# A change to a kernel

A Trainium2 kernel in raw Bass. Each change is traced through the code before it is run; then its result is given, and at the end why.

## The inputs

From the reference program:

~~~python
kernel_name = 'mk_adaln_d1_jaxref_r8_3dc76e'
~~~

The reference program's inputs, by name, type and shape:

~~~text
L0_attn_x: float32 [4, 512, 128]
L0_attn_Wq: float32 [128, 128]
L0_attn_bq: float32 [128]
L0_attn_Wk: float32 [128, 128]
L0_attn_bk: float32 [128]
L0_attn_Wv: float32 [128, 128]
L0_attn_bv: float32 [128]
L0_ffn_ln_w: float32 [128]
L0_ffn_ln_b: float32 [128]
L0_ffn_router_w: float32 [128, 8]
L0_ffn_gate_w: float32 [8, 128, 256]
L0_ffn_up_w: float32 [8, 128, 256]
L0_ffn_down_w: float32 [8, 256, 128]
L0_ffn_sh_gate: float32 [128, 256]
L0_ffn_sh_up: float32 [128, 256]
L0_ffn_sh_down: float32 [256, 128]
L0_c: float32 [4, 128]
L0_wmod: float32 [128, 768]
~~~

## The kernel

This version passes the check below. Parts that the changes do not touch are left out, as marked.

~~~python
from contextlib import ExitStack
import concourse.bass as bass
from concourse import mybir
F32 = mybir.dt.float32
BF16 = mybir.dt.bfloat16
F32R = mybir.dt.float32r
I32 = mybir.dt.int32
ALU = mybir.AluOpType
ACT = mybir.ActivationFunctionType
AX_X = mybir.AxisListType.X
P = 128
B = 4
L = 512
H = 128
T = L // P
NT = B * T
E = 8
I = 256
IC = I // P
NS = NT + E - 1
ZW = 2 * H + 2
REGION = B * L + P
SPARE = E + NS - NT
EPS = 1e-5
LOWEST = -3.3895313892515355e38
RSQRT_MAGIC = float(0x5F3759DF)
ROUND_P = 1.5 * (1 << 23) * P
class Steps:
    def __init__(self, eng, sem):
        self.eng, self.sem, self.count = eng, sem, 0
    def then(self, instruction):
        instruction.then_inc(self.sem, 1)
        self.count += 1
    def done(self):
        self.eng.wait_ge(self.sem, self.count)
    def chain(self, instruction):
        self.then(instruction)
        self.done()
def adaln_block(nc, x, vecs, bv, wmod, wqkv, router_w, w_gu, w_down, sh_gu, sh_down, out):
    regions = nc.dram_tensor("regions", [E * REGION + (SPARE - E) * P, ZW], F32).ap()
    mod_dram = nc.dram_tensor("mod_dram", [B, 5 * H], F32).ap()
    ctx = ExitStack()
    with ctx:
        def sb(name, shape, dt=F32):
            return ctx.enter_context(nc.sbuf_tensor(name, shape, dt))
        def bank(name):
            return ctx.enter_context(nc.psum_tensor(name, [P, 512], F32))
        def sem(name):
            return ctx.enter_context(nc.semaphore(name))
        xs = sb("xs", [P, NT, H])
# ... lines 51 to 56 left out
        w_gu_hi = sb("w_gu_hi", [P, E * 2 * I], F32R)
        w_gu_lo = sb("w_gu_lo", [P, E * 2 * I], F32R)
# ... lines 59 to 76 left out
        cols = sb("cols", [P, 8])
# ... lines 78 to 106 left out
        st2 = sb("st2", [P, NT, 6])
        mv2 = sb("mv2", [P, NT, 2])
# ... lines 109 to 132 left out
        rank_of = sb("rank_of", [P, NT, E])
# ... lines 134 to 144 left out
        slot_exp_i = sb("slot_exp_i", [P, NS], I32)
        slot_row_i = sb("slot_row_i", [P, NS], I32)
        sh_silu = sb("sh_silu", [P, 2, L])
        sh_hid = sb("sh_hid", [P, 4, L])
        xsT = sb("xsT", [P, 2, P])
        xs_hi = sb("xs_hi", [P, 2, P], F32R)
        xs_lo = sb("xs_lo", [P, 2, P], F32R)
        sl_hidT = sb("sl_hidT", [P, 2, IC, P])
        y_sl = w_gu_sb[:, 0:NS * H].rearrange("p (s h) -> p s h", s=NS)
        sl_silu = w_gu_sb[:, NS * H:NS * H + 2 * I].rearrange("p (k i) -> p k i", k=2)
        sl_hid = w_gu_sb[:, NS * H + 2 * I:NS * H + 4 * I].rearrange("p (k i) -> p k i", k=2)
        S = [bank("S0"), bank("S1")]
        PT = [bank("PT0"), bank("PT1")]
        O = [bank("O0"), bank("O1")]
        M = [bank("M0"), bank("M1")]
# ... lines 160 to 162 left out
        ld_gu, ld_down = sem("ld_gu"), sem("ld_down")
# ... lines 164 to 175 left out
        pT_up, pT_done, o_up, x1_done = sem("pT_up"), sem("pT_done"), sem("o_up"), sem("x1_done")
        xres_done, inv_done = sem("xres_done"), sem("inv_done")
        st2_done, mv2_done, h2u_done, h2_done = sem("st2_done"), sem("mv2_done"), sem("h2u_done"), sem("h2_done")
        st3_done, mv3_done, z_done, w_done = sem("st3_done"), sem("mv3_done"), sem("z_done"), sem("w_done")
        gh2_done, xb_done = sem("gh2_done"), sem("xb_done")
        zT_up, xfT_done, xf_split, lg_up, lg_done = sem("zT_up"), sem("xfT_done"), sem("xf_split"), sem("lg_up"), sem("lg_done")
        xf_hi_done, w_hi_done, w_lo_done, sh_hi_done, sh_lo_done = (sem(n) for n in ("xf_hi_done", "w_hi_done", "w_lo_done", "sh_hi_done", "sh_lo_done"))
        top_done, tanh_done, hot_done, seen_done = sem("top_done"), sem("tanh_done"), sem("hot_done"), sem("seen_done")
        total_done, rank_up, rank_read, place_done = sem("total_done"), sem("rank_up"), sem("rank_read"), sem("place_done")
        placed, padded, dummy_stored = sem("placed"), sem("padded"), sem("dummy_stored")
        behind_done, sexp_done, srow_done = sem("behind_done"), sem("sexp_done"), sem("srow_done")
        shg_up, shu_up, shsilu_done, shhid_done = sem("shg_up"), sem("shu_up"), sem("shsilu_done"), sem("shhid_done")
        shd_up, base_done, base_stored = sem("shd_up"), sem("base_done"), sem("base_stored")
        slot_in_sem = [sem(f"slot_in{s}") for s in range(NS)]
        xs_up, xs_done, xhi_done, xlo_done = sem("xs_up"), sem("xs_done"), sem("xhi_done"), sem("xlo_done")
        gu_up, ss_done, sh_done = sem("gu_up"), sem("ss_done"), sem("sh_done")
# ... lines 192 to 196 left out
        WARM = (4, 5, 4, 3, 0)
        CONSTS = 13
        WC = E * 2 * I // B
        SH_BANKS = [M, S, PT, S, PT, S, PT, S]
        def tiles(buf, b):
            return buf[:, T * b:T * b + T]
        def over(ap, shape):
            return ap.broadcast_to(shape)
        block = ctx.enter_context(nc.Block())
        @block.sync
        def _(sp):
            sp.dma_start(vec_rows[:, :], vecs).then_inc(ld_vec, 16)
            sp.dma_start(tiles(xs, 0), x_v[0]).then_inc(ld_x[0], 16)
            sp.dma_start(wmod_sb[:, :], wmod).then_inc(ld_wmod, 16)
            sp.dma_start(wqkv_sb[:, :, :], wqkv).then_inc(ld_wqkv, 16)
            sp.dma_start(bv_rows[:, :], bv.partition_broadcast(B)).then_inc(ld_bv, 16)
            for b in range(1, B):
                sp.dma_start(tiles(xs, b), x_v[b]).then_inc(ld_x[b], 16)
            sp.dma_start(router_sb[:, :], router_w).then_inc(ld_router, 16)
            sp.dma_start(sh_gu_sb[:, :], sh_gu).then_inc(ld_sh_gu, 16)
# ... lines 217 to 230 left out
            def store_base(b):
                sp.wait_ge(base_done, b + 1)
                sp.dma_start(out_v[b], tiles(xs, b)).then_inc(base_stored, 16)
# ... lines 234 to 253 left out
        def _(pool):
            def hot(buf, fill):
                pool.affine_select(out=buf[:, :], in_=buf[:, :], pattern=[[-1, P]], base=0, channel_multiplier=1,
                                   compare_op=ALU.not_equal, fill=fill).then_inc(c_done, 1)
            def ramp(buf, pattern, base=0, channel=0):
                pool.iota(buf, pattern=pattern, base=base, channel_multiplier=channel,
                          allow_small_or_imprecise_dtypes=True).then_inc(c_done, 1)
# ... lines 261 to 284 left out
            def residual(b):
                pool.wait_ge(norm_done, T * (b + 1))
                pool.wait_ge(bc_in[b], 16)
                pool.tensor_tensor(tiles(xs, b), tiles(xs, b), over(bc[:, b, 4:5, :], [P, T, H]),
                                   ALU.add).then_inc(xres_done, 1)
            def gates(b):
                pool.wait_ge(bc_in[b], 16)
                pool.tensor_tensor(sh_down_gb[:, b], sh_down_sb[:, :, :], over(bc[:, b, 1:2, :], [P, IC, H]),
                                   ALU.mult).then_inc(shd_done, 1)
                pool.tensor_copy(tiles(zw, b)[:, :, H + 1:2 * H + 1], over(bc[:, b, 1:2, :], [P, T, H])).then_inc(gate_copied, 1)
            def base_rows(b):
                pool.wait_ge(h2_done, T * (b + 1))
                if b >= 1:
                    pool.wait_ge(xb_done, b)
                pool.tensor_tensor(gh2[:, :, :], h2[:, :, :], over(bc[:, b, 1:2, :], [P, T, H]), ALU.mult).then_inc(gh2_done, 1)
                pool.wait_ge(gh2_done, b + 1)
                pool.tensor_tensor(tiles(xs, b), gh2[:, :, :], tiles(xs, b), ALU.add).then_inc(xb_done, 1)
            def split_rows(b):
                pool.wait_ge(xf_hi_done, b + 1)
                pool.tensor_tensor(xf_lo[:, b, :], xfT[:, :], xf_hi[:, b, :].bitcast(F32), ALU.subtract).then_inc(xf_split, 1)
            def split_weights(b):
                c = slice(WC * b, WC * (b + 1))
                pool.wait_ge(w_hi_done, b + 1)
                pool.tensor_tensor(w_gu_lo[:, c], w_gu_sb[:, c], w_gu_hi[:, c].bitcast(F32), ALU.subtract).then_inc(w_lo_done, 1)
            def place_rows(b):
                pool.wait_ge(place_done, b + 1)
                pool.wait_ge(w_done, b + 1)
                for n in range(T * b, T * b + T):
                    pool.indirect_dma_start(out=regions, out_offset=bass.IndirectOffsetOnAxis(ap=place[:, n:n + 1], axis=0),
                                            in_=zw[:, n, :], in_offset=None).then_inc(placed, 16)
            residual(0)
            pool.wait_ge(ld_sh_down, 16)
            gates(0)
            for b in range(B):
# ... lines 319 to 324 left out
                if b >= 1:
                    base_rows(b - 1)
                    split_rows(b - 1)
                split_weights(b)
                if b >= 2:
                    place_rows(b - 2)
            base_rows(B - 1)
            place_rows(B - 2)
            split_rows(B - 1)
            place_rows(B - 1)
            pool.wait_ge(base_stored, 16 * B)
            pool.wait_ge(dummy_stored, 16)
            for s in range(NS):
                pool.wait_ge(y_done, s + 1)
# ... lines 339 to 341 left out
        def _(act):
            def norm1(b):
                act.wait_ge(r1_done, 1 if b == 0 else 2)
                if b >= 1:
                    act.wait_ge(nT_up, b)
                for t in range(T):
                    n = T * b + t
                    act.activation(normed[:, t, :], xs[:, n, :], ACT.Identity, bias=nmr1[:, n:n + 1],
                                   scale=r1[:, n:n + 1]).then_inc(norm_done, 1)
            def h_rows(b):
                act.wait_ge(nT_up, b + 1)
                act.activation(hT[:, :], M[0][:, :], ACT.Identity, bias=shift_a[:, b:b + 1],
                               scale=scale_a[:, b:b + 1]).then_inc(hT_done, 1)
            def q_rows(b):
                act.wait_ge(q_up, b + 1)
                act.activation(qT[:, :], M[1][:, :], ACT.Identity, bias=bq_h[:, 0:1], scale=1.0 / H).then_inc(qT_done, 1)
            def k_rows(b):
                act.wait_ge(k_up, b + 1)
                act.activation(kT[:, :], M[0][:, :], ACT.Identity, bias=cols[:, 1:2]).then_inc(kT_done, 1)
            def v_rows(b):
                act.wait_ge(v_up, b + 1)
                act.activation(v_sb[:, b % 2], M[1][:, :].rearrange("p (t h) -> p t h", t=T), ACT.Copy).then_inc(v_done, 1)
            def exps(n):
                act.wait_ge(max_done, n + 1)
                if n >= 2:
                    act.wait_ge(pT_up, n - 1)
                act.activation(probs[:, n % 2, :], S[n % 2][:, :], ACT.Exp, bias=neg_max[:, n:n + 1],
                               accum_out=prob_sum[:, n:n + 1]).then_inc(p_done, 1)
            def probs_T(n):
                act.wait_ge(pT_up, n + 1)
                if n >= 2:
                    act.wait_ge(o_up, n - 1)
                act.activation(probsT[:, n % 2, :], PT[n % 2][:, :], ACT.Copy).then_inc(pT_done, 1)
            def xf_rows(b):
                act.wait_ge(zT_up, b + 1)
                if b >= 1:
                    act.wait_ge(lg_up, b)
                    act.wait_ge(xf_split, b)
                act.activation(xfT[:, :], M[0][:, :], ACT.Identity, bias=cols[:, 3:4], scale=cols[:, 2:3]).then_inc(xfT_done, 1)
                act.wait_ge(xfT_done, b + 1)
                act.activation(xf_hi[:, b, :], xfT[:, :], ACT.Copy).then_inc(xf_hi_done, 1)
            def weights_hi(b):
                c = slice(WC * b, WC * (b + 1))
                act.activation(w_gu_hi[:, c], w_gu_sb[:, c], ACT.Copy).then_inc(w_hi_done, 1)
            def shared_silu(k):
                act.wait_ge(shg_up, k + 1)
                if k >= 2:
                    act.wait_ge(shhid_done, k - 1)
                act.activation(sh_silu[:, k % 2, :], SH_BANKS[k][0][:, :], ACT.Silu).then_inc(shsilu_done, 1)
            def score_tanh(b):
                act.wait_ge(top_done, b + 1)
                act.activation(tiles(tanh_top, b), tiles(top, b), ACT.Tanh, scale=0.5).then_inc(tanh_done, 1)
            act.wait_ge(cols_done, 1)
            act.activation(silu_c[:, :], cols[:, 4:8], ACT.Silu).then_inc(silu_done, 1)
            act.wait_ge(cols_done, 2)
            norm1(0)
            act.wait_ge(modc_done, 2)
            h_rows(0)
            q_rows(0)
            k_rows(0)
            exps(0)
            v_rows(0)
            exps(1)
            norm1(1)
            for b in range(B):
                n = T * b
                nxt = b + 1 < B
                probs_T(n)
                if nxt and b >= 1:
                    norm1(b + 1)
                if b >= 2:
                    score_tanh(b - 2)
                exps(n + 2)
                probs_T(n + 1)
                if nxt:
                    h_rows(b + 1)
                exps(n + 3)
                probs_T(n + 2)
                if nxt:
                    q_rows(b + 1)
                    k_rows(b + 1)
# ... lines 423 to 429 left out
                if b == 0:
                    act.wait_ge(ld_sh_gu, 16)
                    act.activation(sh_gu_hi[:, :], sh_gu_sb[:, :], ACT.Copy).then_inc(sh_hi_done, 1)
                    act.wait_ge(ld_gu, 16)
                if b >= 1:
                    xf_rows(b - 1)
                if nxt:
                    exps(n + T)
                weights_hi(b)
                if nxt:
                    exps(n + T + 1)
            shared_silu(2)
            score_tanh(B - 2)
            shared_silu(3)
            xf_rows(B - 1)
            shared_silu(4)
            score_tanh(B - 1)
            for k in range(5, 2 * B):
                shared_silu(k)
            act.wait_ge(w_lo_done, B)
            for s in range(NS + 2):
                if s < NS:
                    act.wait_ge(xs_up, s + 1)
                    if s >= 2:
                        act.wait_ge(xlo_done, s - 1)
                    act.activation(xsT[:, s % 2, :], M[s % 2][:, 0:P], ACT.Identity, bias=cols[:, 3:4],
                                   scale=cols[:, 2:3]).then_inc(xs_done, 1)
                if 1 <= s <= NS:
                    k = s - 1
                    act.wait_ge(gu_up, k + 1)
                    if k >= 2:
                        act.wait_ge(sh_done, k - 1)
# ... lines 462 to 471 left out
        def _(dve):
            small = Steps(dve, dve_step)
            routing = Steps(dve, route_step)
            def rsqrt(v, t, r, mv, lo, hi, done=None, between=()):
                v, t, r = v[:, lo:hi], t[:, lo:hi], r[:, lo:hi]
                q = root_q[:, lo:hi]
                between = list(between)
                def other():
                    if between:
                        between.pop(0)()
                small.then(dve.tensor_scalar(v, mv[:, lo:hi, 1], EPS, None, ALU.add))
                other()
                small.done()
                small.then(dve.tensor_scalar(r.bitcast(I32), v.bitcast(I32), -0.5, RSQRT_MAGIC, ALU.mult, ALU.add))
                other()
                small.done()
                small.then(dve.tensor_tensor(t, r, r, ALU.mult))
                other()
                small.done()
                small.then(dve.scalar_tensor_tensor(out=t, in0=t, scalar=-0.5, in1=v, op0=ALU.mult, op1=ALU.mult))
                other()
                small.done()
                small.then(dve.scalar_tensor_tensor(out=r, in0=t, scalar=1.5, in1=r, op0=ALU.add, op1=ALU.mult))
                other()
                small.done()
                small.then(dve.tensor_tensor(t, r, r, ALU.mult))
                small.then(dve.tensor_scalar(q, r, 0.375, None, ALU.mult))
                other()
                small.done()
                small.then(dve.tensor_tensor(t, t, v, ALU.mult))
                other()
                small.done()
                small.then(dve.scalar_tensor_tensor(out=t, in0=t, scalar=-10.0 / 3.0, in1=t, op0=ALU.add, op1=ALU.mult))
                other()
                small.done()
                small.then(dve.scalar_tensor_tensor(out=r, in0=t, scalar=5.0, in1=q, op0=ALU.add, op1=ALU.mult))
                while between:
                    other()
                small.done()
            def norm1_stats(lo, hi, k, between=()):
                for n in range(lo, hi):
                    dve.bn_stats(st1[:, n, :], xs[:, n, :]).then_inc(st1_done, 1)
                for n in range(lo, hi):
                    dve.wait_ge(st1_done, n + 1)
                    dve.bn_aggr(mv1[:, n, :], st1[:, n, :]).then_inc(mv1_done, 1)
                dve.wait_ge(mv1_done, hi)
                rsqrt(v1, t1, r1, mv1, lo, hi, between=between)
                dve.scalar_tensor_tensor(out=nmr1[:, lo:hi], in0=mv1[:, lo:hi, 0], scalar=-1.0, in1=r1[:, lo:hi],
                                         op0=ALU.mult, op1=ALU.mult).then_inc(r1_done, 1)
            def score_max(n):
                dve.wait_ge(s_up, n + 1)
                dve.tensor_reduce(neg_max[:, n:n + 1], S[n % 2][:, :], AX_X, ALU.max, negate=True).then_inc(max_done, 1)
            def invert_sum(n):
                dve.wait_ge(p_done, n + 1)
                dve.reciprocal(prob_inv[:, n:n + 1], prob_sum[:, n:n + 1]).then_inc(inv_done, 1)
            def attention_out(n):
                dve.wait_ge(inv_done, n + 1)
                dve.wait_ge(xres_done, n // T + 1)
                dve.wait_ge(o_up, n + 1)
                dve.scalar_tensor_tensor(out=xs[:, n, :], in0=O[n % 2][:, 0:H], scalar=prob_inv[:, n:n + 1],
                                         in1=xs[:, n, :], op0=ALU.mult, op1=ALU.add).then_inc(x1_done, 1)
            def norm2_stats(b):
                for n in range(T * b, T * b + T):
                    dve.wait_ge(x1_done, n + 1)
                    dve.bn_stats(st2[:, n, :], xs[:, n, :]).then_inc(st2_done, 1)
                for n in range(T * b, T * b + T):
                    dve.wait_ge(st2_done, n + 1)
                    dve.bn_aggr(mv2[:, n, :], st2[:, n, :]).then_inc(mv2_done, 1)
                dve.wait_ge(mv2_done, T * (b + 1))
            def norm2_centre(n):
                b, t = n // T, n % T
                dve.scalar_tensor_tensor(out=h2u[:, t, :], in0=xs[:, n, :], scalar=mv2[:, n, 0:1], in1=bc[:, b, 3, :],
                                         op0=ALU.subtract, op1=ALU.mult).then_inc(h2u_done, 1)
            def norm2(b, between=()):
                lo, hi = T * b, T * b + T
                norm2_stats(b)
                if b >= 1:
                    dve.wait_ge(h2_done, lo)
                rsqrt(v2, t2, r2, mv2, lo, hi,
                      between=[lambda n=n: norm2_centre(n) for n in range(lo, hi)] + list(between))
                if b >= 1:
                    dve.wait_ge(gh2_done, b)
                for n in range(lo, hi):
                    dve.wait_ge(h2u_done, n + 1)
                    dve.scalar_tensor_tensor(out=h2[:, n - lo, :], in0=h2u[:, n - lo, :], scalar=r2[:, n:n + 1], in1=bc[:, b, 2, :],
                                             op0=ALU.mult, op1=ALU.add).then_inc(h2_done, 1)
            def norm3(b, between=()):
                lo, hi = T * b, T * b + T
                for n in range(lo, hi):
                    dve.wait_ge(h2_done, n + 1)
                    dve.bn_stats(st3[:, n, :], h2[:, n - lo, :]).then_inc(st3_done, 1)
                for n in range(lo, hi):
                    dve.wait_ge(st3_done, n + 1)
                    dve.bn_aggr(mv3[:, n, :], st3[:, n, :]).then_inc(mv3_done, 1)
                dve.wait_ge(mv3_done, hi)
                rsqrt(v3, t3, r3, mv3, lo, hi, between=between)
                for n in range(lo, hi):
                    dve.tensor_scalar(zw[:, n, 0:H], h2[:, n - lo, :], mv3[:, n, 0:1], r3[:, n:n + 1],
                                      ALU.subtract, ALU.mult).then_inc(z_done, 1)
            def shared_hidden(k):
                dve.wait_ge(shsilu_done, k + 1)
                dve.wait_ge(shu_up, k + 1)
                if k >= 4:
                    dve.wait_ge(shd_up, (k - 4) // IC + 1)
                dve.tensor_tensor(sh_hid[:, k % 4, :], sh_silu[:, k % 2, :], SH_BANKS[k][1][:, :], ALU.mult).then_inc(shhid_done, 1)
            def shared_out(b):
                dve.wait_ge(shd_up, b + 1)
                dve.wait_ge(xb_done, b + 1)
                dve.tensor_tensor(tiles(xs, b), O[b % 2][:, :].rearrange("p (t h) -> p t h", t=T), tiles(xs, b),
                                  ALU.add).then_inc(base_done, 1)
            def routes(b):
                lg = M[1][:, 0:T * E].rearrange("p (t e) -> p t e", t=T)
                hot_b, seen_b = onehot[:, b], seen[:, b]
                def largest():
                    dve.wait_ge(lg_up, b + 1)
                    dve.tensor_reduce(tiles(top, b), lg, AX_X, ALU.max).then_inc(top_done, 1)
                def where():
                    dve.wait_ge(top_done, b + 1)
                    dve.tensor_tensor(tiles(is_top, b), lg, over(tiles(top, b).unsqueeze(2), [P, T, E]), ALU.is_equal
                                      ).then_inc(lg_done, 1)
                def candidates():
                    dve.wait_ge(lg_done, b + 1)
                    routing.then(dve.scalar_tensor_tensor(out=tiles(cand, b), in0=tiles(is_top, b), scalar=-float(E),
                                                          in1=over(iota_e[:, :].unsqueeze(1), [P, T, E]), op0=ALU.mult, op1=ALU.add))
                def lowest():
                    routing.done()
                    routing.then(dve.tensor_reduce(tiles(first, b), tiles(cand, b), AX_X, ALU.min))
                def hot():
                    routing.done()
                    dve.tensor_tensor(hot_b, over(iota_e8[:, :].unsqueeze(2), [P, E, T]),
                                      over(tiles(first, b).unsqueeze(1), [P, E, T]), ALU.is_equal).then_inc(hot_done, 1)
                def count_seen():
                    dve.wait_ge(hot_done, b + 1)
                    dve.tensor_tensor_scan(seen_b.rearrange("p e t -> p (e t)"), same_e[:, :, :].rearrange("p e t -> p (e t)"),
                                           hot_b.rearrange("p e t -> p (e t)"), 0.0, ALU.mult, ALU.add).then_inc(seen_done, 1)
                def total():
                    dve.wait_ge(seen_done, b + 1)
                    if b == 0:
                        dve.tensor_copy(seen_all[:, 1, :], seen_b[:, :, T - 1]).then_inc(total_done, 1)
                    else:
                        dve.wait_ge(total_done, b)
                        dve.tensor_tensor(seen_all[:, b + 1, :], seen_all[:, b, :], seen_b[:, :, T - 1], ALU.add).then_inc(total_done, 1)
                def its_region():
                    routing.then(dve.tensor_scalar(tiles(region, b), tiles(first, b), float(E), float(REGION), ALU.add, ALU.mult))
                return [largest, where, candidates, lowest, hot, count_seen, total, its_region]
            def places(b):
                def pick():
                    dve.wait_ge(rank_up, b + 1)
                    dve.tensor_tensor(tiles(rank_of, b), M[1][:, 0:T * E].rearrange("p (e t) -> p t e", e=E),
                                      onehot[:, b].rearrange("p e t -> p t e"), ALU.mult).then_inc(rank_read, 1)
                def add():
                    dve.wait_ge(rank_read, b + 1)
                    routing.then(dve.tensor_reduce(tiles(rank, b), tiles(rank_of, b), AX_X, ALU.add))
                def place_them():
                    routing.done()
                    dve.tensor_tensor(tiles(place, b), tiles(rank, b), tiles(region, b), ALU.add).then_inc(place_done, 1)
                def score():
                    dve.wait_ge(tanh_done, b + 1)
                    dve.tensor_scalar(tiles(zw, b)[:, :, H], tiles(tanh_top, b), 0.5, 0.5, ALU.mult, ALU.add).then_inc(w_done, 1)
                return [pick, add, score, place_them]
            def slot_tables():
                counts = M[1][:, T * E:T * E + E]
                dve.tensor_scalar(count_up[:, :], counts, (P - 1) / 2, ROUND_P, ALU.add, ALU.add).then_inc(rank_read, 1)
                dve.tensor_tensor(behind[:, :], counts, region_at[:, :], ALU.add).then_inc(behind_done, 1)
                dve.wait_ge(rank_read, B + 1)
                small.chain(dve.tensor_scalar(slots_128[:, :], count_up[:, :], -ROUND_P, None, ALU.add))
                small.chain(dve.tensor_tensor_scan(end_128[:, :], ones_e[:, :], slots_128[:, :], 0.0, ALU.mult, ALU.add))
                small.chain(dve.tensor_tensor(slot_past[:, :, :], over(end_128[:, :].unsqueeze(1), [P, NS, E]),
                                              over(iota_s[:, :].unsqueeze(2), [P, NS, E]), ALU.is_le))
                small.then(dve.tensor_reduce(slot_exp[:, :], slot_past[:, :, :], AX_X, ALU.add))
                small.chain(dve.tensor_tensor(past_128[:, :, :], slot_past[:, :, :], over(slots_128[:, :].unsqueeze(1), [P, NS, E]),
                                              ALU.mult))
                small.then(dve.tensor_reduce(start_128[:, :], past_128[:, :, :], AX_X, ALU.add))
                small.chain(dve.scalar_tensor_tensor(out=slot_at[:, :], in0=slot_exp[:, :], scalar=float(REGION), in1=iota_s[:, :],
                                                     op0=ALU.mult, op1=ALU.add))
                dve.tensor_tensor(slot_row_i[:, :], slot_at[:, :], start_128[:, :], ALU.subtract).then_inc(srow_done, 1)
                dve.tensor_scalar(slot_exp_i[:, :], slot_exp[:, :], float(E - 1), None, ALU.min).then_inc(sexp_done, 1)
            def weigh_values(lo, hi):
                for b in range(lo, hi):
                    dve.wait_ge(bc_in[b], 16)
                dve.tensor_tensor(wv_ga[:, lo:hi, :], over(wqkv_sb[:, 2:3, :], [P, hi - lo, H]), bc[:, lo:hi, 0, :],
                                  ALU.mult).then_inc(wv_done, 1)
# ... lines 654 to 706 left out
                    score_max(n + T)
                    score_max(n + T + 1)
                    invert_sum(n + T)
            norm2(B - 1, between=[lambda: shared_hidden(1)] + routes(B - 2))
            norm3(B - 1, between=places(B - 2) + [lambda: shared_hidden(2)])
            shared_hidden(3)
            shared_out(0)
            for step in routes(B - 1):
                step()
            shared_hidden(4)
            for step in places(B - 1):
                step()
            slot_tables()
            shared_hidden(5)
            shared_out(1)
            shared_hidden(6)
            shared_out(2)
            shared_hidden(7)
            shared_out(3)
            for s in range(NS + 3):
                if s < NS:
                    if s >= 2:
                        dve.wait_ge(gu_up, s - 1)
                    dve.wait_ge(xs_done, s + 1)
                    dve.tensor_copy(xs_hi[:, s % 2, :], xsT[:, s % 2, :]).then_inc(xhi_done, 1)
                    dve.wait_ge(xhi_done, s + 1)
                    dve.tensor_tensor(xs_lo[:, s % 2, :], xsT[:, s % 2, :], xs_hi[:, s % 2, :].bitcast(F32),
                                      ALU.subtract).then_inc(xlo_done, 1)
                if 1 <= s <= NS:
                    k = s - 1
# ... lines 737 to 746 left out
        def _(pe):
            def transposes(dst, src_of, count):
                for t in range(count):
                    last = pe.transpose(dst[:, t * P:(t + 1) * P], src_of(t), ident[:, :])
                return last
            def split_product(dst, l_hi, l_lo, r_hi, r_lo):
                pe.matmul(dst, l_hi, r_hi, start=True, stop=False)
                pe.matmul(dst, l_hi, r_lo, start=False, stop=False)
                return pe.matmul(dst, l_lo, r_hi, start=False, stop=True)
            def rows_T(b):
                pe.wait_ge(norm_done, T * (b + 1))
                if b >= 3:
                    pe.wait_ge(xfT_done, b - 2)
                elif b >= 1:
                    pe.wait_ge(kT_done, b)
                else:
                    pe.wait_ge(cols_done, 1)
                transposes(M[0], lambda t: normed[:, t, :], T).then_inc(nT_up, 1)
            def q_product(b):
                pe.wait_ge(hT_done, b + 1)
                if b >= 3:
                    pe.wait_ge(rank_read, b - 2)
                elif b >= 1:
                    pe.wait_ge(v_done, b)
                else:
                    pe.wait_ge(modc_done, 2)
                pe.matmul(M[1][:, :], wqkv_sb[:, 0, :], hT[:, :], start=True, stop=True).then_inc(q_up, 1)
            def k_product(b):
                pe.matmul(M[0][:, :], wqkv_sb[:, 1, :], hT[:, :], start=True, stop=True).then_inc(k_up, 1)
            def v_product(b):
                pe.wait_ge(qT_done, b + 1)
                pe.wait_ge(wv_done, 1 if b == 0 else 2)
                for t in range(T):
                    last = pe.matmul(M[1][:, t * H:(t + 1) * H], hT[:, t * P:(t + 1) * P], wv_ga[:, b, :], start=True, stop=True)
                last.then_inc(v_up, 1)
            def scores(n):
                b, t = n // T, n % T
                if t == 0:
                    pe.wait_ge(kT_done, b + 1)
                if n >= 2:
                    pe.wait_ge(p_done, n - 1)
                pe.matmul(S[n % 2][:, :], qT[:, t * P:(t + 1) * P], kT[:, :], start=True, stop=False)
                pe.matmul(S[n % 2][:, t * P:(t + 1) * P], ident_b[:, :], mask_diag[:, :], start=False, stop=True).then_inc(s_up, 1)
            def probs_up(n):
                pe.wait_ge(p_done, n + 1)
                if n >= 2:
                    pe.wait_ge(pT_done, n - 1)
                transposes(PT[n % 2], lambda k: probs[:, n % 2, k * P:(k + 1) * P], T).then_inc(pT_up, 1)
            def attend(n):
                pe.wait_ge(pT_done, n + 1)
                if n % T == 0:
                    pe.wait_ge(v_done, n // T + 1)
                if n >= 2:
                    pe.wait_ge(x1_done, n - 1)
                for k in range(T):
                    last = pe.matmul(O[n % 2][:, 0:H], probsT[:, n % 2, k * P:(k + 1) * P], v_sb[:, n // T % 2, k, :], start=(k == 0), stop=(k == T - 1))
                last.then_inc(o_up, 1)
            def z_T(b):
                pe.wait_ge(z_done, T * (b + 1))
                if b + 2 < B:
                    pe.wait_ge(kT_done, b + 3)
                else:
                    pe.wait_ge(xfT_done, b)
                    pe.wait_ge(shsilu_done, 1)
                transposes(M[0], lambda t: zw[:, T * b + t, 0:H], T).then_inc(zT_up, 1)
            def logits(b):
                pe.wait_ge(xfT_done, b + 1)
                if b + 2 < B:
                    pe.wait_ge(v_done, b + 3)
                else:
                    pe.wait_ge(rank_read, b)
                    pe.wait_ge(shhid_done, 1)
                for t in range(T):
                    last = pe.matmul(M[1][:, t * E:(t + 1) * E], xfT[:, t * P:(t + 1) * P], router_sb[:, :], start=True, stop=True)
                last.then_inc(lg_up, 1)
            def rank_product(b):
                pe.wait_ge(lg_done, b + 1)
                if b == B - 2:
                    pe.wait_ge(shhid_done, 1)
                pe.wait_ge(hot_done, b + 1)
                r = M[1][:, 0:T * E]
                pe.matmul(r, not_before[:, :], onehot[:, b].rearrange("p e t -> p (e t)"), start=True, stop=False)
                pe.wait_ge(seen_done, b + 1)
                if b >= 1:
                    pe.wait_ge(total_done, b)
                    pe.matmul(r, ones_b[:, :], over(seen_all[:, b, :].unsqueeze(2), [P, E, T]), start=False, stop=False)
                last = pe.matmul(r, ones_b[:, :], seen[:, b].rearrange("p e t -> p (e t)"), start=False, stop=True)
                if b == B - 1:
                    pe.wait_ge(total_done, B)
                    last = pe.matmul(M[1][:, T * E:T * E + E], ones_b[:, :], seen_all[:, B, :], start=True, stop=True)
                last.then_inc(rank_up, 1)
            def shared_in(k):
                b, c = k // IC, k % IC
                gate, up = SH_BANKS[k]
                if k == 0:
                    pe.wait_ge(sh_lo_done, 1)
                    pe.wait_ge(rank_read, B - 2)
                    pe.wait_ge(xfT_done, B - 2)
                elif k <= 2:
                    pe.wait_ge(p_done, NT)
                    pe.wait_ge(pT_done, NT)
                else:
                    pe.wait_ge(shhid_done, k - 1)
                if c == 0:
                    pe.wait_ge(xf_split, b + 1)
                cg, cu = slice(c * P, (c + 1) * P), slice(I + c * P, I + (c + 1) * P)
                split_product(gate[:, :], sh_gu_hi[:, cg], sh_gu_lo[:, cg], xf_hi[:, b, :], xf_lo[:, b, :]).then_inc(shg_up, 1)
                split_product(up[:, :], sh_gu_hi[:, cu], sh_gu_lo[:, cu], xf_hi[:, b, :], xf_lo[:, b, :]).then_inc(shu_up, 1)
            def shared_out(b):
                pe.wait_ge(shhid_done, IC * (b + 1))
                pe.wait_ge(shd_done, b + 1)
                if b >= 2:
                    pe.wait_ge(base_done, b - 1)
                else:
                    pe.wait_ge(x1_done, NT)
                for t in range(T):
                    for c in range(IC):
                        last = pe.matmul(O[b % 2][:, t * H:(t + 1) * H], sh_hid[:, (IC * b + c) % 4, t * P:(t + 1) * P], sh_down_gb[:, b, c, :],
                                         start=(c == 0), stop=(c == IC - 1))
                last.then_inc(shd_up, 1)
            def keep_warm(count):
                for _ in range(count):
                    pe.matmul(O[0][:, :], warm[:, 0:P], warm[:, :], start=True, stop=True)
# ... lines 870 to 892 left out
            for b in range(B):
# ... lines 894 to 900 left out
                    rows_T(b + 1)
                scores(n + 3)
                attend(n + 1)
                if b >= 2:
                    rank_product(b - 2)
                probs_up(n + 2)
                if nxt:
                    q_product(b + 1)
                else:
                    shared_in(0)
                attend(n + 2)
                if nxt:
                    k_product(b + 1)
                probs_up(n + 3)
# ... lines 915 to 930 left out
            shared_out(0)
            rank_product(B - 2)
            shared_in(3)
            z_T(B - 1)
            shared_in(4)
            logits(B - 1)
            shared_out(1)
            rank_product(B - 1)
            shared_in(5)
            shared_in(6)
            shared_out(2)
            shared_in(7)
# ... lines 943 to 949 left out
            def slot_T(s):
                pe.wait_ge(slot_in_sem[s], 16)
                if s >= 2:
                    pe.wait_ge(xs_done, s - 1)
                else:
                    pe.wait_ge(xfT_done, B)
                pe.transpose(M[s % 2][:, 0:P], zw[:, s, 0:H], ident[:, :]).then_inc(xs_up, 1)
            def slot_in(s):
                pe.wait_ge(xlo_done, s + 1)
                if s >= 2:
                    pe.wait_ge(sh_done, s - 1)
                else:
                    pe.wait_ge(shhid_done, IC * B)
                cols_e = bass.ds(expert[s] * (2 * I), 2 * I)
                split_product(S[s % 2][:, :], xs_hi[:, s % 2, :], xs_lo[:, s % 2, :], w_gu_hi[:, cols_e], w_gu_lo[:, cols_e]
                              ).then_inc(gu_up, 1)
            def slot_hid_T(s):
                pe.wait_ge(sh_done, s + 1)
                if s >= 2:
                    pe.wait_ge(ht_done, s - 1)
                transposes(PT[s % 2], lambda c: sl_hid[:, s % 2, c * P:(c + 1) * P], IC).then_inc(ht_up, 1)
            def slot_out(s):
                pe.wait_ge(ht_done, s + 1)
                if s >= 2:
                    pe.wait_ge(y_done, s - 1)
                else:
                    pe.wait_ge(base_done, B)
                for c in range(IC):
                    last = pe.matmul(O[s % 2][:, 0:H], sl_hidT[:, s % 2, c, :],
                                     w_down_sb[:, bass.ds(expert[s] * (IC * H) + c * H, H)], start=(c == 0), stop=(c == IC - 1))
                last.then_inc(y_up, 1)
# ... lines 981 to 990 left out
def kernel(**inputs):
# ... lines 992 to 1010 left out
    args = [nc.dram_tensor(k, v.shape, mybir.dt.from_np(v.dtype), kind="ExternalInput").ap() for k, v in arrays.items()]
    out = nc.dram_tensor("out_0", (B * L + SPARE * P, H), F32, kind="ExternalOutput").ap()
# ... lines 1013 to 1016 left out
~~~

## The check

Each version is built for the chip and then run in the instruction-level simulator with its race detector on. The run must end, and the outputs must be finite and agree with the reference within bounds. A version can fail by a data race, a semaphore race, a deadlock, NaN or inf, wrong values, a read of memory that it has not written, or a refusal by the build. The simulator fills memory that was never written with NaN and refuses most reads of bytes that still belong to an earlier tile.

## Change 1, to the kernel above

~~~diff
--- before.py
+++ after.py
@@ -145,10 +145,11 @@
         slot_exp_i = sb("slot_exp_i", [P, NS], I32)
         slot_row_i = sb("slot_row_i", [P, NS], I32)
         sh_silu = sb("sh_silu", [P, 2, L])
+        sh_up = sb("sh_up", [P, 2, L])
         sh_hid = sb("sh_hid", [P, 4, L])
-        xsT = sb("xsT", [P, 2, P])
-        xs_hi = sb("xs_hi", [P, 2, P], F32R)
-        xs_lo = sb("xs_lo", [P, 2, P], F32R)
+        xsT = sb("xsT", [P, 3, P])
+        xs_hi = sb("xs_hi", [P, 3, P], F32R)
+        xs_lo = sb("xs_lo", [P, 3, P], F32R)
         sl_hidT = sb("sl_hidT", [P, 2, IC, P])
         y_sl = w_gu_sb[:, 0:NS * H].rearrange("p (s h) -> p s h", s=NS)
         sl_silu = w_gu_sb[:, NS * H:NS * H + 2 * I].rearrange("p (k i) -> p k i", k=2)
@@ -185,6 +186,7 @@
         placed, padded, dummy_stored = sem("placed"), sem("padded"), sem("dummy_stored")
         behind_done, sexp_done, srow_done = sem("behind_done"), sem("sexp_done"), sem("srow_done")
         shg_up, shu_up, shsilu_done, shhid_done = sem("shg_up"), sem("shu_up"), sem("shsilu_done"), sem("shhid_done")
+        shup_done = sem("shup_done")
         shd_up, base_done, base_stored = sem("shd_up"), sem("base_done"), sem("base_stored")
         slot_in_sem = [sem(f"slot_in{s}") for s in range(NS)]
         xs_up, xs_done, xhi_done, xlo_done = sem("xs_up"), sem("xs_done"), sem("xhi_done"), sem("xlo_done")
@@ -200,6 +202,8 @@
         SH_BANKS = [M, S, PT, S, PT, S, PT, S]
         def tiles(buf, b):
             return buf[:, T * b:T * b + T]
+        def rank_psum(b):
+            return O[0][:, H:H + T * E] if b < B - 2 else M[1][:, 0:T * E]
         def over(ap, shape):
             return ap.broadcast_to(shape)
         block = ctx.enter_context(nc.Block())
@@ -312,6 +316,13 @@
                 for n in range(T * b, T * b + T):
                     pool.indirect_dma_start(out=regions, out_offset=bass.IndirectOffsetOnAxis(ap=place[:, n:n + 1], axis=0),
                                             in_=zw[:, n, :], in_offset=None).then_inc(placed, 16)
+            def shared_hidden(k):
+                pool.wait_ge(shsilu_done, k + 1)
+                pool.wait_ge(shup_done, k)
+                pool.wait_ge(shhid_done, k)
+                if k >= 4:
+                    pool.wait_ge(shd_up, (k - 4) // IC + 1)
+                pool.tensor_tensor(sh_hid[:, k % 4, :], sh_silu[:, k % 2, :], sh_up[:, k % 2, :], ALU.mult).then_inc(shhid_done, 1)
             residual(0)
             pool.wait_ge(ld_sh_down, 16)
             gates(0)
@@ -325,13 +336,20 @@
                 if b >= 1:
                     base_rows(b - 1)
                     split_rows(b - 1)
-                split_weights(b)
                 if b >= 2:
                     place_rows(b - 2)
+                if b >= 1:
+                    split_weights(b - 1)
+            shared_hidden(1)
+            shared_hidden(2)
             base_rows(B - 1)
+            shared_hidden(3)
+            shared_hidden(4)
             place_rows(B - 2)
             split_rows(B - 1)
+            shared_hidden(5)
             place_rows(B - 1)
+            split_weights(B - 1)
             pool.wait_ge(base_stored, 16 * B)
             pool.wait_ge(dummy_stored, 16)
             for s in range(NS):
@@ -382,12 +400,19 @@
                 act.activation(xf_hi[:, b, :], xfT[:, :], ACT.Copy).then_inc(xf_hi_done, 1)
             def weights_hi(b):
                 c = slice(WC * b, WC * (b + 1))
+                if b == 0:
+                    act.wait_ge(ld_gu, 16)
                 act.activation(w_gu_hi[:, c], w_gu_sb[:, c], ACT.Copy).then_inc(w_hi_done, 1)
             def shared_silu(k):
                 act.wait_ge(shg_up, k + 1)
                 if k >= 2:
                     act.wait_ge(shhid_done, k - 1)
                 act.activation(sh_silu[:, k % 2, :], SH_BANKS[k][0][:, :], ACT.Silu).then_inc(shsilu_done, 1)
+            def shared_up(k):
+                act.wait_ge(shu_up, k + 1)
+                if k >= 3:
+                    act.wait_ge(shhid_done, k - 1)
+                act.activation(sh_up[:, k % 2, :], SH_BANKS[k][1][:, :], ACT.Copy).then_inc(shup_done, 1)
             def score_tanh(b):
                 act.wait_ge(top_done, b + 1)
                 act.activation(tiles(tanh_top, b), tiles(top, b), ACT.Tanh, scale=0.5).then_inc(tanh_done, 1)
@@ -400,22 +425,23 @@
             q_rows(0)
             k_rows(0)
             exps(0)
+            exps(1)
             v_rows(0)
-            exps(1)
-            norm1(1)
             for b in range(B):
                 n = T * b
                 nxt = b + 1 < B
                 probs_T(n)
-                if nxt and b >= 1:
+                if nxt:
                     norm1(b + 1)
+                exps(n + 2)
+                probs_T(n + 1)
+                if nxt:
+                    h_rows(b + 1)
+                exps(n + 3)
                 if b >= 2:
                     score_tanh(b - 2)
-                exps(n + 2)
-                probs_T(n + 1)
-                if nxt:
-                    h_rows(b + 1)
-                exps(n + 3)
+                if b >= 1:
+                    weights_hi(b - 1)
                 probs_T(n + 2)
                 if nxt:
                     q_rows(b + 1)
@@ -430,29 +456,34 @@
                 if b == 0:
                     act.wait_ge(ld_sh_gu, 16)
                     act.activation(sh_gu_hi[:, :], sh_gu_sb[:, :], ACT.Copy).then_inc(sh_hi_done, 1)
-                    act.wait_ge(ld_gu, 16)
                 if b >= 1:
                     xf_rows(b - 1)
                 if nxt:
                     exps(n + T)
-                weights_hi(b)
                 if nxt:
                     exps(n + T + 1)
+            shared_up(1)
             shared_silu(2)
+            shared_up(2)
             score_tanh(B - 2)
             shared_silu(3)
+            shared_up(3)
+            weights_hi(B - 1)
+            shared_silu(4)
+            shared_up(4)
             xf_rows(B - 1)
-            shared_silu(4)
+            shared_silu(5)
+            shared_up(5)
             score_tanh(B - 1)
-            for k in range(5, 2 * B):
+            for k in range(6, 2 * B):
                 shared_silu(k)
             act.wait_ge(w_lo_done, B)
             for s in range(NS + 2):
                 if s < NS:
                     act.wait_ge(xs_up, s + 1)
-                    if s >= 2:
-                        act.wait_ge(xlo_done, s - 1)
-                    act.activation(xsT[:, s % 2, :], M[s % 2][:, 0:P], ACT.Identity, bias=cols[:, 3:4],
+                    if s >= 3:
+                        act.wait_ge(xlo_done, s - 2)
+                    act.activation(xsT[:, s % 3, :], M[s % 2][:, 0:P], ACT.Identity, bias=cols[:, 3:4],
                                    scale=cols[:, 2:3]).then_inc(xs_done, 1)
                 if 1 <= s <= NS:
                     k = s - 1
@@ -530,21 +561,26 @@
                 dve.wait_ge(o_up, n + 1)
                 dve.scalar_tensor_tensor(out=xs[:, n, :], in0=O[n % 2][:, 0:H], scalar=prob_inv[:, n:n + 1],
                                          in1=xs[:, n, :], op0=ALU.mult, op1=ALU.add).then_inc(x1_done, 1)
-            def norm2_stats(b):
-                for n in range(T * b, T * b + T):
-                    dve.wait_ge(x1_done, n + 1)
-                    dve.bn_stats(st2[:, n, :], xs[:, n, :]).then_inc(st2_done, 1)
-                for n in range(T * b, T * b + T):
-                    dve.wait_ge(st2_done, n + 1)
-                    dve.bn_aggr(mv2[:, n, :], st2[:, n, :]).then_inc(mv2_done, 1)
-                dve.wait_ge(mv2_done, T * (b + 1))
+                if n % T >= 1:
+                    norm2_stats(n - 1)
+                if n % T >= 2:
+                    norm2_aggr(n - 2)
+            def norm2_stats(n):
+                dve.wait_ge(x1_done, n + 1)
+                dve.bn_stats(st2[:, n, :], xs[:, n, :]).then_inc(st2_done, 1)
+            def norm2_aggr(n):
+                dve.wait_ge(st2_done, n + 1)
+                dve.bn_aggr(mv2[:, n, :], st2[:, n, :]).then_inc(mv2_done, 1)
             def norm2_centre(n):
                 b, t = n // T, n % T
                 dve.scalar_tensor_tensor(out=h2u[:, t, :], in0=xs[:, n, :], scalar=mv2[:, n, 0:1], in1=bc[:, b, 3, :],
                                          op0=ALU.subtract, op1=ALU.mult).then_inc(h2u_done, 1)
             def norm2(b, between=()):
                 lo, hi = T * b, T * b + T
-                norm2_stats(b)
+                norm2_stats(hi - 1)
+                norm2_aggr(hi - 2)
+                norm2_aggr(hi - 1)
+                dve.wait_ge(mv2_done, hi)
                 if b >= 1:
                     dve.wait_ge(h2_done, lo)
                 rsqrt(v2, t2, r2, mv2, lo, hi,
@@ -571,6 +607,8 @@
             def shared_hidden(k):
                 dve.wait_ge(shsilu_done, k + 1)
                 dve.wait_ge(shu_up, k + 1)
+                if k >= 1:
+                    dve.wait_ge(shhid_done, k)
                 if k >= 4:
                     dve.wait_ge(shd_up, (k - 4) // IC + 1)
                 dve.tensor_tensor(sh_hid[:, k % 4, :], sh_silu[:, k % 2, :], SH_BANKS[k][1][:, :], ALU.mult).then_inc(shhid_done, 1)
@@ -617,7 +655,7 @@
             def places(b):
                 def pick():
                     dve.wait_ge(rank_up, b + 1)
-                    dve.tensor_tensor(tiles(rank_of, b), M[1][:, 0:T * E].rearrange("p (e t) -> p t e", e=E),
+                    dve.tensor_tensor(tiles(rank_of, b), rank_psum(b).rearrange("p (e t) -> p t e", e=E),
                                       onehot[:, b].rearrange("p e t -> p t e"), ALU.mult).then_inc(rank_read, 1)
                 def add():
                     dve.wait_ge(rank_read, b + 1)
@@ -707,30 +745,27 @@
                     score_max(n + T)
                     score_max(n + T + 1)
                     invert_sum(n + T)
-            norm2(B - 1, between=[lambda: shared_hidden(1)] + routes(B - 2))
-            norm3(B - 1, between=places(B - 2) + [lambda: shared_hidden(2)])
-            shared_hidden(3)
+            norm2(B - 1, between=routes(B - 2))
+            norm3(B - 1, between=places(B - 2))
             shared_out(0)
             for step in routes(B - 1):
                 step()
-            shared_hidden(4)
             for step in places(B - 1):
                 step()
             slot_tables()
-            shared_hidden(5)
             shared_out(1)
             shared_hidden(6)
+            shared_hidden(7)
             shared_out(2)
-            shared_hidden(7)
             shared_out(3)
             for s in range(NS + 3):
                 if s < NS:
-                    if s >= 2:
-                        dve.wait_ge(gu_up, s - 1)
+                    if s >= 3:
+                        dve.wait_ge(gu_up, s - 2)
                     dve.wait_ge(xs_done, s + 1)
-                    dve.tensor_copy(xs_hi[:, s % 2, :], xsT[:, s % 2, :]).then_inc(xhi_done, 1)
+                    dve.tensor_copy(xs_hi[:, s % 3, :], xsT[:, s % 3, :]).then_inc(xhi_done, 1)
                     dve.wait_ge(xhi_done, s + 1)
-                    dve.tensor_tensor(xs_lo[:, s % 2, :], xsT[:, s % 2, :], xs_hi[:, s % 2, :].bitcast(F32),
+                    dve.tensor_tensor(xs_lo[:, s % 3, :], xsT[:, s % 3, :], xs_hi[:, s % 3, :].bitcast(F32),
                                       ALU.subtract).then_inc(xlo_done, 1)
                 if 1 <= s <= NS:
                     k = s - 1
@@ -765,7 +800,7 @@
             def q_product(b):
                 pe.wait_ge(hT_done, b + 1)
                 if b >= 3:
-                    pe.wait_ge(rank_read, b - 2)
+                    pe.wait_ge(lg_done, b - 2)
                 elif b >= 1:
                     pe.wait_ge(v_done, b)
                 else:
@@ -798,6 +833,8 @@
                     pe.wait_ge(v_done, n // T + 1)
                 if n >= 2:
                     pe.wait_ge(x1_done, n - 1)
+                if n % T == 0 and n // T == B - 1:
+                    pe.wait_ge(rank_read, B - 3)
                 for k in range(T):
                     last = pe.matmul(O[n % 2][:, 0:H], probsT[:, n % 2, k * P:(k + 1) * P], v_sb[:, n // T % 2, k, :], start=(k == 0), stop=(k == T - 1))
                 last.then_inc(o_up, 1)
@@ -813,18 +850,20 @@
                 pe.wait_ge(xfT_done, b + 1)
                 if b + 2 < B:
                     pe.wait_ge(v_done, b + 3)
+                elif b == B - 2:
+                    pe.wait_ge(shhid_done, 1)
                 else:
                     pe.wait_ge(rank_read, b)
-                    pe.wait_ge(shhid_done, 1)
                 for t in range(T):
                     last = pe.matmul(M[1][:, t * E:(t + 1) * E], xfT[:, t * P:(t + 1) * P], router_sb[:, :], start=True, stop=True)
                 last.then_inc(lg_up, 1)
             def rank_product(b):
-                pe.wait_ge(lg_done, b + 1)
-                if b == B - 2:
-                    pe.wait_ge(shhid_done, 1)
+                if b < B - 2:
+                    pe.wait_ge(x1_done, T * (b + 3) - 2)
+                else:
+                    pe.wait_ge(lg_done, b + 1)
+                r = rank_psum(b)
                 pe.wait_ge(hot_done, b + 1)
-                r = M[1][:, 0:T * E]
                 pe.matmul(r, not_before[:, :], onehot[:, b].rearrange("p e t -> p (e t)"), start=True, stop=False)
                 pe.wait_ge(seen_done, b + 1)
                 if b >= 1:
@@ -840,7 +879,7 @@
                 gate, up = SH_BANKS[k]
                 if k == 0:
                     pe.wait_ge(sh_lo_done, 1)
-                    pe.wait_ge(rank_read, B - 2)
+                    pe.wait_ge(lg_done, B - 2)
                     pe.wait_ge(xfT_done, B - 2)
                 elif k <= 2:
                     pe.wait_ge(p_done, NT)
@@ -859,6 +898,7 @@
                     pe.wait_ge(base_done, b - 1)
                 else:
                     pe.wait_ge(x1_done, NT)
+                    pe.wait_ge(rank_read, B - 2)
                 for t in range(T):
                     for c in range(IC):
                         last = pe.matmul(O[b % 2][:, t * H:(t + 1) * H], sh_hid[:, (IC * b + c) % 4, t * P:(t + 1) * P], sh_down_gb[:, b, c, :],
@@ -901,13 +941,13 @@
                     rows_T(b + 1)
                 scores(n + 3)
                 attend(n + 1)
+                probs_up(n + 2)
+                if nxt:
+                    q_product(b + 1)
+                else:
+                    shared_in(0)
                 if b >= 2:
                     rank_product(b - 2)
-                probs_up(n + 2)
-                if nxt:
-                    q_product(b + 1)
-                else:
-                    shared_in(0)
                 attend(n + 2)
                 if nxt:
                     k_product(b + 1)
@@ -931,12 +971,12 @@
             shared_out(0)
             rank_product(B - 2)
             shared_in(3)
+            shared_in(4)
             z_T(B - 1)
-            shared_in(4)
+            shared_in(5)
             logits(B - 1)
             shared_out(1)
             rank_product(B - 1)
-            shared_in(5)
             shared_in(6)
             shared_out(2)
             shared_in(7)
@@ -961,7 +1001,7 @@
                 else:
                     pe.wait_ge(shhid_done, IC * B)
                 cols_e = bass.ds(expert[s] * (2 * I), 2 * I)
-                split_product(S[s % 2][:, :], xs_hi[:, s % 2, :], xs_lo[:, s % 2, :], w_gu_hi[:, cols_e], w_gu_lo[:, cols_e]
+                split_product(S[s % 2][:, :], xs_hi[:, s % 3, :], xs_lo[:, s % 3, :], w_gu_hi[:, cols_e], w_gu_lo[:, cols_e]
                               ).then_inc(gu_up, 1)
             def slot_hid_T(s):
                 pe.wait_ge(sh_done, s + 1)
~~~

### Trace

1. The diff, hunk by hunk (B=4, T=4, IC=2).
- New `sh_up` [P,2,L]; `xsT`, `xs_hi`, `xs_lo` go from 2 to 3 slots.
- New semaphore `shup_done`.
- `rank_psum(b)`: `O[0][:, 128:160]` for b=0,1, else `M[1][:, 0:32]`.
- Pool gains `shared_hidden(k)`, a second incrementer of `shhid_done`.
- Pool order: `split_weights` one trip later; `shared_hidden(1..5)` in the tail.
- ACT: `ld_gu` wait moves into `weights_hi(0)`; new `shared_up(k)` copies `SH_BANKS[k][1]` to `sh_up`.
- ACT order: `norm1`, `score_tanh`, `weights_hi` move; the tail is reordered; slots use `s % 3`.
- DVE: norm2 statistics move into `attention_out`; `shared_hidden` waits `shhid_done >= k`; `pick` reads `rank_psum(b)`; hidden 1..5 leave DVE; `shared_hidden(7)` goes before `shared_out(2)`; slots use `s % 3`.
- PE: waits change in `q_product`, `attend`, `logits`, `rank_product`, `shared_in(0)`, `shared_out`; `rank_product(b-2)` and `shared_in(4)`, `shared_in(5)` move; `slot_in` uses `s % 3`.

2. Lines left out: the DVE main loop (654-706), PE 915-930 and 943-949, ACT 423-429 and Pool 319-324 are not printed, so the places of `shared_hidden(0)`, `places(0..1)`, `z_T(B-2)` and `logits(B-2)` are not quoted here.

3. New operands. Pool's `tensor_tensor(sh_hid, sh_silu, sh_up)` has SBUF operands only, which GpSimd may use. ACT reads PSUM in `shared_up`, which is legal. `sh_up[:, k % 2]` is written by `shared_up(k)`, whose increment brings `shup_done` to k (first call k=1), and Pool waits `shup_done >= k` before reading. SBUF grows by 4096 + 3×512 = 5632 bytes per partition; the total cannot be formed from the printed lines.

4. Can the tail deadlock? Pool order: hidden 1, 2, `base_rows(3)`, hidden 3, 4, `place_rows(2)`, `split_rows(3)`, hidden 5.
- Hidden 3 needs silu(3) and up(3), hence PE `shared_in(3)`, which follows `rank_product(2)`. That waits `lg_done >= 3` and `hot_done >= 3` from `routes(2)`, run inside `norm2(3)`'s `rsqrt`, which needs nothing from Pool's tail.
- `base_rows(3)` waits `h2_done >= 16`, from `norm2(3)`, which needs `gh2_done >= 3` from `base_rows(2)` in the loop.
- Hidden 4 waits `shd_up >= 1` from PE `shared_out(0)` (needs `shhid_done >= 2`), and silu(4), up(4) from `shared_in(4)`: c = 0, b = 2, waits `shhid_done >= 3` and `xf_split >= 3`. Both come earlier on Pool.
- ACT `xf_rows(3)` waits `zT_up >= 4`; PE `z_T(3)` follows `shared_in(4)` and waits `z_done >= 16` from `norm3(3)`.
- `shared_in(5)` waits `shhid_done >= 4` (hidden 3), c = 1. ACT silu(5) follows `xf_rows(3)`. Pool `split_rows(3)` needs `xf_hi_done >= 4` from `xf_rows(3)`, then hidden 5.
- `shared_out(1)` on PE waits `shhid_done >= 4`; `shared_in(6)` waits 5 and `xf_split >= 4`; `shared_in(7)` waits 6; `shared_out(2)` waits 6 and `base_done >= 1`.
- DVE hidden 6 waits `shhid_done >= 6`, `shd_up >= 2`; hidden 7 waits 7, `shu_up >= 8`, `shd_up >= 2`. PE `shared_out(2)` needs neither.
No cycle appears among these lines.

5. Is `shhid_done` ambiguous with two incrementers? Each `shared_hidden(k)`, on Pool or DVE, waits `shhid_done >= k` before its increment to k+1. The increments form one chain, so each value has one source.

6. Bank M[1]. `q_product(3)` waits `lg_done >= 1`, the increment of `where` for b=0, which itself waited `top_done`; rank 0 no longer lives in M[1]. `shared_in(0)` writes M[0], M[1] after `lg_done >= 2` and `xfT_done >= 2`. `logits(2)` waits `shhid_done >= 1`, the DVE read of M[1] by hidden 0. `rank_product(2)` waits `lg_done >= 3`. `logits(3)` waits `rank_read >= 3`. Each write follows the last reader's increment.

7. Bank O[0] with ranks. `rank_product(0)` runs in trip b=2, n=8, before `attend(10)`. It waits `x1_done >= T*(0+3)-2 = 10`, so `attention_out(8)`, the O[0] read, and 9 are complete. `rank_product(1)` in trip 3 waits 14, covering n=12, 13. Its `start=True` clears the written-bits of the bank, but `attend(8)` finished its group earlier and `attend(10)` opens its own afterwards; the Trainium skill's page "PSUM — Partial Sum Buffer" states that matmuls start and complete in program order and that the flag clears bits, not data. Columns 128:160 keep their values under `attend`.

8. Who orders DVE's `pick(0)` read of `O[0][:, 128:160]` against PE's later writes into O[0]? `pick` waits only `rank_up >= 1`. PE issues `attend(10)` straight after `rank_product(0)`, and it writes `O[0][:, 0:128]`. Its waits are `pT_done >= 11` and `x1_done >= 9`. The new wait `rank_read >= B - 3` has the condition `n % T == 0 and n // T == B - 1`, so it holds only for n=12. `attend(10)` therefore never waits for `pick(0)`. The reverse order, pick after `attend(10)`, needs DVE to have passed `o_up >= 11` first, that is `attention_out(10)` issued before `places(0)`. The printed tail puts `places(B-2)` inside `norm3(B-1)`; the matching call for b=0 is in unprinted lines.

9. What did the earlier order fix about that call? Before the change `rank_product(0)` came before `q_product(3)`, which waited `rank_read >= 1`, and `attend(10)` came after `q_product(3)`. So `pick(0)` completed before `attend(10)` was issued. `attention_out(10)` waits `o_up >= 11`, so on DVE's in-order queue `pick(0)` stands before `attention_out(10)`, or the earlier version would hang. The diff has no hunk in that loop, so the order stands. DVE has then seen at most `o_up >= 10` when it reads O[0].

10. Following this: `rank_up` reaches 1, DVE starts `pick(0)` on bank O[0], and PE, with `pT_done >= 11` met, starts the four matmuls of `attend(10)` into the same bank on all 128 partitions. No semaphore joins them in either direction. The same PSUM page says two engines on one bank and quadrant collide even at disjoint columns, and that guarding must go by bank. Trip 3 repeats it: `shared_in(0)` formerly waited `rank_read >= 2` before `attend(14)`, so `pick(1)` precedes `attention_out(14)`, and `attend(14)` now waits only `pT_done >= 15`, `x1_done >= 13`. The added `rank_read` waits cover `attend(12)` and `shared_out(0)`, not n=10 or 14.

11. No hang results from the move: `rank_product(0)` needs `x1_done >= 10`, which needs `attention_out(9)` before `pick(0)` on DVE; that position is in unprinted lines and stays open.

12. Remaining places.
- Banks S and PT: `shared_in(k)` waits `shhid_done >= k-1`, hidden k-2, which waited silu(k-2) and up(k-2), the bank's readers.
- `sh_up[k % 2]` reuse waits `shhid_done >= k-1` for k ≥ 3.
- Slots: ACT's write of slot `s % 3` waits `xlo_done >= s-2`, DVE waits `gu_up >= s-2`; both name trip s-3.
- Norm2: statistics for t=0,1,2 come from `attention_out`, t=3 from `norm2`; counts reach 4 per batch in order, given `attention_out` precedes `norm2(b)`.
- Weights: `weights_hi` 0..2 in the loop and 3 in the tail match `split_weights`; `w_lo_done` reaches 4.

13. Weighing. The unordered pair on bank O[0], `pick(0)` against `attend(10)`, follows from printed waits on every schedule and is a PSUM bank conflict. The open alternative is a hang if `pick(0)` precedes `attention_out(9)`, and a build refusal for space cannot be excluded. The forecast is a data race reported in trip b=2.

Verdict before the run: it fails with a data race (chance of passing: 17 in 100).

### Result

The version failed with a data race.

~~~text
PsumBankConflict: PSUM bank conflict (core 0): PE WRITE(O0) and the earlier DVE READ(O0) both use PSUM bank 4, partitions 0-31, and nothing orders them: the earlier instruction is DVE instruction #196 and engine PE is only synchronized with DVE instructions through #181.
Prior Instruction I-1393 : DVE TensorTensor wait:S[rank_up]>=1 out=[dt.float32@rank_of_set:[[128, 128], [1, 32]]] in=[dt.float32@O0_set+128:[[512, 128], [1, 4], [4, 8]], dt.bfloat16@onehot_set:[[128, 128], [1, 4], [4, 8]]] op=AluOpType.mult  update:S[rank_read]++1
Current Instruction I-2245 :  PE Matmult wait:S[x1_done]>=9 out=[dt.float32@O0_set:[[512, 128], [1, 128]]] in=[dt.float32@v_sb_set:[[1024, 128], [1, 128]], dt.float32@probsT_set:[[1024, 128], [1, 128]]] start_tensor_calc=True stop_tensor_calc=False tile_size=(128, 128) tile_position=(0, 0) 
~~~

## Trying a fix

Steps 8 to 10 found this fault: I-1393 is `pick(0)`, DVE instruction #196, reading `O0_set+128`; I-2245, waiting `x1_done>=9`, is `attend(10)`. PE knows DVE only through #181, so `attend(10)` and, likewise, `attend(14)` need the matching `rank_read` count.

~~~diff
--- before.py
+++ after.py
@@ -834,6 +834,6 @@
                 if n >= 2:
                     pe.wait_ge(x1_done, n - 1)
-                if n % T == 0 and n // T == B - 1:
-                    pe.wait_ge(rank_read, B - 3)
+                if n % T == 2 and n // T >= 2:
+                    pe.wait_ge(rank_read, n // T - 1)
                 for k in range(T):
                     last = pe.matmul(O[n % 2][:, 0:H], probsT[:, n % 2, k * P:(k + 1) * P], v_sb[:, n // T % 2, k, :], start=(k == 0), stop=(k == T - 1))
~~~

`attend(10)` now waits `rank_read >= 1` and `attend(14)` waits 2, so each follows the pick of ranks 0 or 1. `attend(12)` stays covered by PE order, and `shared_out(0)` keeps its wait. The earlier version completed each pick before those attends, so no cycle is expected. Remaining risks are a warm-up matmul into O[0] in left-out lines, the unprinted place of `pick(1)` against `attention_out(13)`, and a fault in the reordered tail that the run had not reached. Chance of passing: 85 in 100.

The patched version passed the check.

In the patched version the check finds no race and no hang. The places of the warm-up matmuls into `O[0]` and of `pick(1)` are in left-out lines, so the pass, not the printed code, answers the risks named for them. The patch cures the fault: `attend(10)` and `attend(14)` now wait for the pick that reads their bank, though the second wait was not run alone. At n=12 the old wait had become redundant. What is given up is PE's freedom to issue those attends before the pick; the moved ranks and the new orders stay. The patched version was not run on a chip.

## Why change 1 failed

The deciding rule comes from the Trainium skill's page "PSUM — Partial Sum Buffer": two engines on one bank and quadrant collide even at disjoint columns, so a guard has to go by bank and quadrant, and here both accesses cover all 128 partitions. Before the change ranks 0 and 1 lay in `M[1]`, and the `rank_read` waits of `q_product` and `shared_in(0)` protected them.

On a chip (not run), an overlap would raise `PSUM_COLLISION` and could corrupt the ranks read.

The trace in hindsight. Steps 8 to 10 decided it, and step 9 derived the unprinted DVE order from the earlier `rank_read` waits.

Step 12 overstates: "`shared_in(k)` waits `shhid_done >= k-1`" holds for k = 3 to 7; k = 1, 2 wait `p_done >= 16` and `pT_done >= 16`.

Step 6 ("by hidden 0"), step 11 and step 12's norm2 order rested on left-out lines. The failing run settles step 11's hang, since `pick(0)` ran, and step 13's space doubt, since the kernel built. Step 10's second pair, `pick(1)` against `attend(14)`, was not reported by that run; the patched version orders it with `rank_read >= 2`, and its pass shows that trip 3 does not hang either.

To carry over. When a matmul result moves into spare columns of a PSUM bank that another matmul group keeps using, list for the result's write and for its read every access, read or write, that another engine makes to the same bank and quadrants, and check that semaphores order each pair, directly or through a chain. Evaluate a conditional wait at each index to see which writes it really covers.
